# A change to a kernel

A Trainium2 kernel in raw Bass. Each change is traced through the code before it is run; then its result is given, and at the end why.

## The inputs

From the reference program:

~~~python
kernel_name = 'mk_early_fusion_d1_tok_img256_r4_139581'
~~~

The reference program's inputs, by name, type and shape:

~~~text
x: float32 [64, 64, 75, 3]
txt: float32 [64, 32, 64]
L0_tok_A: float32 [75, 75]
L0_tok_W0: float32 [3, 128]
L0_tok_b0: float32 [128]
L0_tok_g0: float32 [128]
L0_tok_be0: float32 [128]
L0_tok_m0: float32 [128]
L0_tok_v0: float32 [128]
L0_tok_W1: float32 [128, 128]
L0_tok_b1: float32 [128]
L0_tok_g1: float32 [128]
L0_tok_be1: float32 [128]
L0_tok_m1: float32 [128]
L0_tok_v1: float32 [128]
L0_tok_W2: float32 [128, 64]
L0_tok_b2: float32 [64]
L0_tok_g2: float32 [64]
L0_tok_be2: float32 [64]
L0_tok_m2: float32 [64]
L0_tok_v2: float32 [64]
L0_attn_Wq: float32 [64, 64]
L0_attn_bq: float32 [64]
L0_attn_Wk: float32 [64, 64]
L0_attn_bk: float32 [64]
L0_attn_Wv: float32 [64, 64]
L0_attn_bv: float32 [64]
L0_ffn_ln_w: float32 [64]
L0_ffn_ln_b: float32 [64]
L0_ffn_W: float32 [64, 64]
L0_ffn_b: float32 [64]
~~~

## The kernel

This version passes the check below. Parts that the changes do not touch are left out, as marked.

~~~python
from contextlib import ExitStack
import numpy as np
import concourse.bass as bass
from concourse import mybir
F32 = mybir.dt.float32
F16 = mybir.dt.float16
BF16 = mybir.dt.bfloat16
I32 = mybir.dt.int32
ALU = mybir.AluOpType
ACT = mybir.ActivationFunctionType
AX_X = mybir.AxisListType.X
RMAX = bass.bass_isa.ReduceOp.max
P = 128
B, T, V, CIN = 64, 64, 75, 3
FRAMES = B * T
C = 128
D = 64
# ... lines 18 to 20 left out
QUART = 4
GF = 5
PH = 3
PQ = 2
R = GF * V // PH
GV = GF * V
GROUPS = 205
QF = GROUPS * GF
QROWS = QF * V
# ... lines 30 to 40 stand in the diff
FW = FR * D
SPAN = [(0, 2), (1, 3), (3, 2)]
BAND0 = [0, 2 * V, 5 * V]
BANDW = 7 * V
def band_pieces():
    out = []
    for ph in range(PH):
        r = 0
        while r < R:
            flat = ph * R + r
            f, v = divmod(flat, V)
            n = min(V - v, R - r)
            out.append((ph, f, r, v, n))
# ... lines 54 to 60 stand in the diff
    def sb(name, shape, dt=F32):
        return ctx.enter_context(nc.sbuf_tensor(name, shape, dt))
    def sem(name):
        return ctx.enter_context(nc.semaphore(name))
    with ctx:
        ps = ctx.enter_context(nc.psum_tensor("ps", [P, 8, 512], F32))
        AThi = sb("AThi", [P, BANDW], F16)
        ATlo = sb("ATlo", [P, BANDW], F16)
        abar = sb("abar", [P, PH, 32])
        W0K = sb("W0K", [P, QUART, C], F16)
        W1hi = sb("W1hi", [P, C], F16)
        W1lo = sb("W1lo", [P, C], F16)
        negb1 = sb("negb1", [P, PH, C])
# ... lines 74 to 92 stand in the diff
            return ctx.enter_context(nc.sbuf_tensor(name, shape, dt))
# ... lines 94 to 101 stand in the diff
        bandc = sb("bandc", [P, 7])
        w0 = sb("w0", [P, CIN])
        w1 = sb("w1", [P, C])
        w2 = sb("w2", [P, D])
        cols = sb("cols", [P, 2, 5])
        row1 = sb("row1", [P, 5, C])
        row2 = sb("row2", [P, 5, D])
        rc = sb("rc", [P, 4, 2])
        r1 = sb("r1", [P, 4, C])
        r2 = sb("r2", [P, 4, D])
# ... lines 112 to 119 stand in the diff
        bpart = sb("bpart", [P, 3], F16)
# ... lines 121 to 134 stand in the diff
        chain = sem("vector_chain")
        id_made = sem("ident_made")
        var_ready = sem("var_ready")
        root_ready = sem("root_ready")
        max_ready = sem("max_ready")
        max_all = sem("max_all")
        stack_ready = sem("stack_ready")
        stack_t = sem("stack_transposed")
        cvec_ready = sem("cvec_ready")
        const_ready = sem("const_ready")
        abar_ready = sem("abar_ready")
# ... lines 146 to 198 stand in the diff
                              par1.rearrange("i c -> (i c)").partition_broadcast(P)).then_inc(loaded, 16)
# ... lines 200 to 230 stand in the diff
                def link(ins):
                    done[0] += 1
                    ins.then_inc(chain, 1)
                    dve.wait_ge(chain, done[0])
                def together(steps):
                    for ins in steps:
                        ins.then_inc(chain, 1)
# ... lines 238 to 259 stand in the diff
                         (r2, row2[:, 1, :], row2[:, 0, :], row2[:, 2, :], row2[:, 3, :], b2r[:]))
                together([v_.reciprocal(r[:, 2, :], r[:, 1, :]) for r, g, b, be, m, bias in folds])
                together([v_.tensor_tensor(r[:, 3, :], r[:, 2, :], r[:, 2, :], ALU.mult) for r, g, b, be, m, bias in folds])
                together([v_.tensor_tensor(r[:, 3, :], r[:, 3, :], r[:, 0, :], ALU.mult) for r, g, b, be, m, bias in folds])
                together([v_.tensor_scalar(r[:, 3, :], r[:, 3, :], -0.5, 1.5, ALU.mult, ALU.add)
                          for r, g, b, be, m, bias in folds])
                together([v_.tensor_tensor(r[:, 2, :], r[:, 2, :], r[:, 3, :], ALU.mult) for r, g, b, be, m, bias in folds])
                together([v_.tensor_tensor(r[:, 2, :], r[:, 2, :], g, ALU.mult) for r, g, b, be, m, bias in folds])
                together([v_.tensor_tensor(r[:, 3, :], b, m, ALU.subtract) for r, g, b, be, m, bias in folds])
                together([v_.tensor_tensor(r[:, 3, :], r[:, 3, :], r[:, 2, :], ALU.mult) for r, g, b, be, m, bias in folds])
                together([v_.tensor_tensor(bias, r[:, 3, :], be, ALU.add) for r, g, b, be, m, bias in folds])
                together([v_.tensor_scalar(w0[:], w0[:], rc[:, 2, 0:1], None, ALU.mult),
                          v_.tensor_tensor(w1[:], w1[:], r1[:, 2, :], ALU.mult),
# ... lines 273 to 280 stand in the diff
                link(v_.scalar_tensor_tensor(sc[:, 2:3], sc[:, 1:2], mxa[:, 2:3], mxa[:, 3:4], ALU.mult, ALU.add))
                link(v_.tensor_copy(sc[:, 3:4], mxa[:, 4:5]))
                link(v_.tensor_scalar(sc[:, 0:4], sc[:, 0:4], 1e-30, None, ALU.max))
# ... lines 284 to 379 stand in the diff
        def sem(name):
            return ctx.enter_context(nc.semaphore(name))
        ZW = GV + 3
        zst = sb("z_static", [P, 2, ZW + 1], F16)
        y0hi = sb("y0hi", [P, 2, QUART, PH * C], F16)
        y0lo = sb("y0lo", [P, 2, QUART, PH * C], F16)
# ... lines 386 to 390 left out
        zst_loaded = [sem(f"z_static_loaded{i}") for i in range(2)]
        zst_clear = sem("z_static_clear")
# ... lines 393 to 400 left out
        y1_ready = sem("y1_ready")
        y1_done = sem("y1_done")
        pooled_ready = sem("pooled_ready")
        staged = sem("staged")
        stored = [sem(f"pooled_stored{i}") for i in range(2)]
        Y0B, Z1B, Y1B = 0, 4, 6
# ... lines 407 to 424 stand in the diff
            body(LAST, 0, LAST // 2 - 1, last=True)
        def late(n, k):
            return not isinstance(n, int) or n >= k
        def pooled_rows(it):
            return pooled_dram.rearrange("(q f) c -> q f c", q=QUART)[:, bass.ds(it * GF, GF)]
        with nc.Block() as block:
# ... lines 431 to 454 stand in the diff
                    sp.wait_ge(stored[par], (GROUPS + 1 - par) // 2 * QUART * 16)
            @block.tensor
            def _(pe):
                def layer0(it, par, loads):
                    if late(it, 1):
                        pe.wait_ge(y0f_done, it * PQ)
# ... lines 461 to 467 stand in the diff
                            last = nc.tensor.matmul(ps[:, Y0B + q, ph * C:(ph + 1) * C], zst[rows, par, ph * R:ph * R + P],
                                                    W0K[rows, q, :], start=True, stop=True, skip_group_check=True)
                    last.then_inc(y0_ready, 1)
                def mix(it, par, q):
                    m = it * QUART + q
                    if q < PQ:
# ... lines 474 to 512 left out
                def body(it, par, pair, last=False):
                    for q in range(QUART):
                        mix(it, par, q)
                        if q == 1 and not last:
                            layer0(it + 1, 1 - par, pair + 2)
                        if q == QUART - 1 and late(it, 1):
                            pool_joints(it - 1, 1 - par, it * PQ + (PQ if last else PQ + 1))
                        if q >= 2:
                            layer1(it, q - 2)
                        elif late(it, 1):
                            layer1(it - 1, q + 2)
# ... lines 524 to 526 left out
                pe.wait_ge(staged, LAST)
                pool_joints(LAST, 0, GROUPS * PQ)
            @block.scalar
            def _(act):
                def y0_high(it, par, q):
                    act.wait_ge(y0_ready, it + 1)
                    nc.scalar.activation(y0hi[0:R, par, q, :], ps[0:R, Y0B + q, 0:PH * C], ACT.Relu).then_inc(y0hi_done, 1)
                def y0_whole(it, q):
                    nc.scalar.activation(y0f[0:R, q, :], ps[0:R, Y0B + q, 0:PH * C], ACT.Relu).then_inc(y0f_done, 1)
                def z1_high(it, q):
                    act.wait_ge(z1_ready, it * QUART + q + 1)
                    nc.scalar.activation(z1hi[:, q, 0:GV], ps[:, Z1B + q % 2, 0:GV],
                                         ACT.Identity).then_inc(z1hi_done, 1)
                def stage_pool(it, par, half):
# ... lines 541 to 543 left out
                    nc.scalar.activation(stage[:, par], ps[:, Y0B, PLC:PLC + C], ACT.Identity).then_inc(staged, 1)
# ... lines 545 to 548 left out
                def body(it, par, pair, last=False):
                    z1_high(it, 0)
                    z1_high(it, 1)
                    if not last:
                        y0_high(it + 1, 1 - par, 0)
                        y0_whole(it + 1, 0)
                        y0_high(it + 1, 1 - par, 1)
                    z1_high(it, 2)
                    if not last:
                        y0_whole(it + 1, 1)
                        y0_high(it + 1, 1 - par, 2)
                    z1_high(it, 3)
                    if not last:
                        y0_high(it + 1, 1 - par, 3)
                    if late(it, 1):
                        stage_pool(it - 1, 1 - par, pair)
# ... lines 565 to 567 left out
            def _(pool):
                def y0_low(it, par, q):
                    pool.wait_ge(y0f_done, it * PQ + q + 1)
                    nc.gpsimd.tensor_tensor(y0lo[0:R, par, q, :], y0f[0:R, q, :], y0hi[0:R, par, q, :],
                                            ALU.subtract).then_inc(y0lo_by_pool, 1)
                for q in range(PQ):
                    y0_low(0, 0, q)
                def body(it, par, pair, last=False):
                    if not last:
                        for q in range(PQ):
                            y0_low(it + 1, 1 - par, q)
# ... lines 579 to 585 stand in the diff
                    dve.wait_ge(y0hi_done, it * QUART + q + 1)
                    nc.vector.scalar_tensor_tensor(y0lo[0:R, par, q, :], ps[0:R, Y0B + q, 0:PH * C], 0.0,
                                                   y0hi[0:R, par, q, :], ALU.max, ALU.subtract).then_inc(y0lo_by_dve, 1)
                def z1_low(it, q):
                    dve.wait_ge(z1hi_done, it * QUART + q + 1)
                    nc.vector.tensor_tensor(z1lo[:, q, 0:GV], ps[:, Z1B + q % 2, 0:GV],
                                            z1hi[:, q, 0:GV], ALU.subtract).then_inc(z1lo_done, 1)
                def relu1(it, par, q):
                    dve.wait_ge(y1_ready, it * QUART + q + 1)
                    nc.vector.tensor_tensor(y1[0:R, par, q, :], ps[0:R, Y1B + q % 2, 0:PH * C],
                                            negb1[0:R].rearrange("p f c -> p (f c)"), ALU.max).then_inc(y1_done, 1)
                for q in range(PQ, QUART):
                    y0_low(0, 0, q)
                def body(it, par, pair, last=False):
                    z1_low(it, 0)
                    if late(it, 1):
                        relu1(it - 1, 1 - par, 2)
                    z1_low(it, 1)
                    if late(it, 1):
                        relu1(it - 1, 1 - par, 3)
                    z1_low(it, 2)
                    relu1(it, par, 0)
                    if not last:
                        y0_low(it + 1, 1 - par, 2)
                    z1_low(it, 3)
                    relu1(it, par, 1)
                    if not last:
                        y0_low(it + 1, 1 - par, 3)
# ... lines 614 to 616 left out
def fuse(nc, ps, pooled_dram, h2_dram, txt, weights, W2s, b2row, ident, out):
    with ExitStack() as keep:
# ... lines 619 to 626 left out
        ones = kept("ones_b", [P, P], BF16)
# ... lines 628 to 637 left out
def tokens(nc, ps, pooled_dram, txt, weights, W2s, b2row, ident, w4, wcol, wrow,
# ... lines 639 to 641 left out
    v_ = nc.vector
    NT = FRAMES // P
    TG = 4
    BG = 8
    with ExitStack() as ctx:
        def sb(name, shape, dt=F32):
            return ctx.enter_context(nc.sbuf_tensor(name, shape, dt))
        def sem(name):
            return ctx.enter_context(nc.semaphore(name))
# ... lines 651 to 670 left out
        var_ready = sem("var_ready2")
        root_ready = sem("root_ready2")
        with nc.Block() as block:
            @block.sync
            def _(sp):
                sp.dma_start(h[T:S], txt.rearrange("b s d -> s b d")).then_inc(txt_loaded, 16)
                for g in range(NT // TG):
                    src = pooled_dram[g * TG * P:(g + 1) * TG * P, :].rearrange("(n p) c -> p n c", p=P)
                    sp.dma_start(parts[:, g * TG:(g + 1) * TG], src).then_inc(parts_loaded[g], 16)
            @block.scalar
            def _(act):
# ... lines 682 to 688 left out
                for g in range(NT // TG):
                    act.wait_ge(turned, g + 1)
                    nc.scalar.activation(pooledT[:, g * TG * P:(g + 1) * TG * P], ps[:, g % 2, :],
                                         ACT.Identity).then_inc(turned_out, 1)
                act.wait_ge(var_ready, 1)
                nc.scalar.activation(st[:, 2, :], st[:, 1, :], ACT.Sqrt).then_inc(root_ready, 1)
            @block.vector
            def _(dve):
                done = [0]
                def link(ins):
                    done[0] += 1
                    ins.then_inc(chain, 1)
                    dve.wait_ge(chain, done[0])
# ... lines 702 to 724 left out
                def finish(g):
                    dve.wait_ge(tok_ready, g + 1)
                    v_.tensor_tensor(h[0:T, g * BG:(g + 1) * BG, :],
                                     ps[0:T, 2 + g % 2, :].rearrange("p (b d) -> p b d", b=BG),
                                     b2row[0:T].rearrange("p (one d) -> p one d", one=1).to_broadcast([T, BG, D]),
                                     ALU.add).then_inc(tok_done, 1)
# ... lines 731 to 741 left out
                v_.tensor_tensor(st[:, 0, :], bs[:, :, 1], bs[:, :, 4], ALU.add).then_inc(chain, 1)
                v_.tensor_tensor(st[:, 5, :], bs[:, :, 2], bs[:, :, 5], ALU.add).then_inc(chain, 1)
# ... lines 744 to 748 left out
                v_.tensor_scalar(st[:, 1, :], st[:, 5, :], 1.0 / D, EPS, ALU.mult, ALU.add).then_inc(var_ready, 1)
                dve.wait_ge(root_ready, 1)
# ... lines 751 to 788 left out
def attention(nc, ps, h2_dram, h2r, h2_loaded, ident, wq, wk, wv, bqk, bvrow, h, mean, rstd):
    v_ = nc.vector
# ... lines 791 to 794 left out
    with ExitStack() as ctx:
        def sb(name, shape, dt=F32):
            return ctx.enter_context(nc.sbuf_tensor(name, shape, dt))
        def sem(name):
            return ctx.enter_context(nc.semaphore(name))
# ... lines 800 to 834 left out
        def steps(eng, body):
            for t in range(4):
                body(t, lambda lag, t=t: t - lag >= 0)
            with eng.Fori(4, NG) as t:
                body(t, lambda lag: True)
            for t in range(NG, NG + 4):
                body(t, lambda lag, t=t: t - lag < NG)
        def grp(g, n=GB):
            return bass.ds(g * n, n)
        with nc.Block() as block:
            @block.sync
            def _(sp):
                ready = 0
                for c in range(FCH):
                    need = -(-(c + 1) * P * FR // (GB * S))
                    with sp.Fori(ready, need) as g:
                        sp.wait_ge(h2_done, g + 1)
                        sp.dma_start(h2_dram.rearrange("(b s) d -> s b d", s=S)[:, grp(g)], h2[:, grp(g)]).then_inc(stored, 16)
                    sp.wait_ge(stored, need * 16)
                    if c >= 1:
                        sp.wait_ge(h2_loaded, c * 16)
                    sp.dma_start(h2r[:, c, :], h2_dram.rearrange("(c p n) d -> c p (n d)", c=FCH, p=P)[c]).then_inc(h2_loaded, 16)
                    ready = need
            @block.gpsimd
            def _(pool):
                def body(t, on):
                    if on(0):
                        g = t
                        if not isinstance(g, int) or g >= 1:
                            pool.wait_ge(hn_ready, g)
                        nc.gpsimd.tensor_tensor(hc[:], h[:, grp(g), :], spread(mean[:, grp(g)], S, GB),
                                                ALU.subtract).then_inc(centred, 1)
                        pool.wait_ge(centred, g + 1)
                        if not isinstance(g, int) or g >= 1:
                            pool.wait_ge(hT_ready, g)
                        nc.gpsimd.tensor_tensor(hn[:], hc[:], spread(rstd[:, grp(g)], S, GB), ALU.mult).then_inc(hn_ready, 1)
                    if on(4):
                        g = t - 4
                        pool.wait_ge(av_done, g + 1)
                        nc.gpsimd.tensor_tensor(h2[:, grp(g), :], h2[:, grp(g), :], h[:, grp(g), :],
                                                ALU.add).then_inc(h2_done, 1)
# ... lines 876 to 930 left out
            def _(act):
                def body(t, on):
                    if on(3):
                        g = t - 3
                        act.wait_ge(prT_ready, g + 1)
                        nc.scalar.activation(prT[:].rearrange("p b s -> p (b s)"), ps[0:S, PT, 0:GB * S],
                                             ACT.Identity).then_inc(prT_done, 1)
                    if on(1):
                        g = t - 1
                        act.wait_ge(qk_ready, g + 1)
                        for i, o in enumerate((qT, kT)):
                            nc.scalar.activation(o[:].rearrange("p g s -> p (g s)"), ps[:, QK, i * GP * S:(i + 1) * GP * S],
                                                 ACT.Identity, bias=bqk[:, i:i + 1]).then_inc(qk_done, 1)
                    if on(0):
                        g = t
                        act.wait_ge(hT_ready, g + 1)
                        nc.scalar.activation(hT[:].rearrange("p g s -> p (g s)"), ps[:, HT, 0:GP * S],
                                             ACT.Identity).then_inc(hT_done, 1)
                    if on(2):
# ... lines 950 to 953 left out
                        nc.scalar.activation(pr[:].rearrange("p b s -> p (b s)"), dif[:].rearrange("p b s -> p (b s)"),
                                             ACT.Exp, scale=SCALE).then_inc(exp_done, 1)
                steps(act, body)
            @block.vector
            def _(dve):
                def body(t, on):
# ... lines 960 to 965 left out
                    if on(2):
# ... lines 967 to 969 left out
                        v_.tensor_reduce(top[:].rearrange("p (i j) -> p i j", i=2), scores, AX_X, ALU.max).then_inc(top_done, 1)
                    if on(3):
                        g = t - 3
                        dve.wait_ge(exp_done, g + 1)
                        v_.tensor_reduce(den[:, grp(g)].rearrange("p (j i) -> p i j", i=2), pr[:].rearrange("p (i j) s -> p i j s", i=2),
                                         AX_X, ALU.add).then_inc(den_done, 1)
                    if on(2):
# ... lines 977 to 980 left out
                        v_.tensor_tensor(dif[:].rearrange("p (i j) s -> p i j s", i=2), scores,
                                         top[:].rearrange("p (i j one) -> p i j one", i=2, one=1).to_broadcast([S, 2, GP, S]),
                                         ALU.subtract).then_inc(dif_done, 1)
                    if on(1):
                        g = t - 1
                        dve.wait_ge(val_ready, g + 1)
                        v_.tensor_tensor(val[:, grp(g), :], ps[0:S, VB, 0:GB * D].rearrange("p (b d) -> p b d", d=D),
                                         bvrow[0:S].rearrange("p (one d) -> p one d", one=1).to_broadcast([S, GB, D]),
                                         ALU.add).then_inc(val_done, 1)
                    if on(3):
                        g = t - 3
                        dve.wait_ge(den_done, g + 1)
                        v_.reciprocal(inv[:, grp(g)], den[:, grp(g)]).then_inc(inv_done, 1)
                steps(dve, body)
def feed_forward(nc, ps, h2, h2_loaded, ident, wf, pct, ones, brow, out):
    v_ = nc.vector
# ... lines 997 to 1002 left out
    with ExitStack() as ctx:
        def sb(name, shape, dt=F32):
            return ctx.enter_context(nc.sbuf_tensor(name, shape, dt))
        def sem(name):
            return ctx.enter_context(nc.semaphore(name))
# ... lines 1008 to 1045 left out
        def steps(eng, body, before=None):
            for s in range(CH):
                if before:
                    before(s)
                body(s, s, lambda lag, s=s: s - lag >= 0)
            with eng.Fori(1, ITERS) as it:
                for c in range(CH):
                    body(it * CH + c, c, lambda lag: True)
            for s in range(N, N + LAG):
                body(s, s - N, lambda lag, s=s: 0 <= s - lag < N)
# ... lines 1056 to 1058 left out
        with nc.Block() as block:
            @block.sync
            def _(sp):
                for c in range(CH):
                    sp.wait_ge(out_done, c + 1)
                    sp.dma_start(out_rows[c], h2[:, c, :]).then_inc(stored, 16)
                sp.wait_ge(stored, CH * 16)
            @block.gpsimd
            def _(pool):
# ... lines 1068 to 1073 left out
                def first(c):
# ... lines 1075 to 1080 left out
                def body(s, c, on):
                    if on(2):
                        n, b = s - 2, c % 2
                        pool.wait_ge(parts_done, 2 * n + 2)
                        if late(n, 2):
                            pool.wait_ge(gn_done, n - 1)
                        inverse_roots(s2, q2, var, rs, b, n, var_done, rs_done)
# ... lines 1088 to 1091 left out
                def body(s, c, on):
                    if on(0):
                        act.wait_ge(x_ready, s + 1)
                        if late(s, 2):
                            act.wait_ge(y_ready, s - 1)
                        nc.scalar.activation(th[:, c % 2, :], ps[:, c, :], ACT.Tanh).then_inc(th_done, 1)
                    if on(1):
                        n, cn = s - 1, (c - 1) % CH
                        act.wait_ge(y_ready, n + 1)
                        if late(n, NG):
                            act.wait_ge(gn_done, n - NG + 1)
                        nc.scalar.activation(g_[:, cn % NG].rearrange("p r d -> p (r d)"), ps[:, cn, :],
                                             ACT.Silu).then_inc(g_done, 1)
                    if on(4):
                        n, b = s - 4, c % 2
                        act.wait_ge(gT_ready, n + 1)
                        if late(n, 2):
                            act.wait_ge(x_ready, n - 2 + CH + 1)
                        nc.scalar.activation(gT[:, b, :], ps[:, TB + b, :], ACT.Identity).then_inc(gT_done, 1)
                steps(act, body)
            @block.tensor
            def _(pe):
                def first(c):
# ... lines 1115 to 1140 left out
            def _(dve):
# ... lines 1142 to 1163 left out
                def first(c):
# ... lines 1165 to 1198 left out
def kernel(**inputs):
# ... lines 1200 to 1203 left out
    x_v = frames.reshape(QUART, ZK, ZF, GF, V, CIN).transpose(4, 1, 0, 3, 5, 2).reshape(V, ZK, QUART * GF * CIN * ZF)
# ... lines 1205 to 1230 left out
~~~

## The check

Each version is built for the chip and then run in the instruction-level simulator with its race detector on. The run must end, and the outputs must be finite and agree with the reference within bounds. A version can fail by a data race, a semaphore race, a deadlock, NaN or inf, wrong values, a read of memory that it has not written, or a refusal by the build. The simulator fills memory that was never written with NaN and refuses most reads of bytes that still belong to an earlier tile. The race detector takes semaphore waits and drains, with what follows from them, as order. Queue order serves between TensorE's matmuls and transposes, except in the row-tile case below; on another engine it does not order a compute instruction's write after an earlier compute instruction's read, whatever the distance. It also counts as data races, when nothing orders them, two engines on one PSUM bank and 32-partition quadrant, reads included; two matmuls from different row tiles of one tiling mode into one bank and quadrant; and two Pool instructions in which different Q7 cores both read or both write the same 16 partitions, the cores being counted from each operand's start partition. A wait on an engine's compute instruction covers its earlier compute instructions. Most reads of SBUF or PSUM bytes last written under another tensor's name are refused, padding included.

## Change 1, to the kernel above

~~~diff
--- before.py
+++ after.py
@@ -30,11 +30,6 @@
 ZF = 41
 ZK = GROUPS // ZF
 ZN = ZK * QUART
-ZROWS = ZF * GV
-ZPAD = P - R
-ZCOLS = (QROWS + ZPAD + 1) // 2 * 2
-REGIONS = [(0, 2), (2, 4), (4, 5)]
-XLOADS = 3
 ITERS = 30
 FCH = 6
 FR = B * S // P // FCH
@@ -54,7 +49,7 @@
             r += n
     return out
 def build(nc, x_v, txt, AT, A, W0T, W1, W2, par01, par1, par2, weights, out):
-    zs = nc.dram_tensor("z_parts", [ZK, QUART, 2, CIN, ZROWS], F16, kind="Internal").ap()
+    zs = nc.dram_tensor("z_rows", [QUART, 2, CIN, GROUPS, GV], F16, kind="Internal").ap()
     h2_dram = nc.dram_tensor("h2_rows", [B * S, D], F32, kind="Internal").ap()
     pooled_dram = nc.dram_tensor("pooled_rows", [QUART * QF, C], F32, kind="Internal").ap()
     ctx = ExitStack()
@@ -74,19 +69,14 @@
         W2s = sb("W2s", [P, D])
         b2row = sb("b2row", [P, D])
         ident = sb("ident", [P, P])
-        z_loaded = [sem("z_near_loaded"), sem("z_far_loaded")]
-        with nc.sbuf_tensor("zk", [P, ZCOLS], F16) as zk:
-            setup(nc, ps, x_v, AT, A, W0T, W1, W2, par01, par1, par2, zs, zk, z_loaded,
+        z_stored = sem("z_stored")
+        with nc.sbuf_tensor("zp", [P, ZN, 2, GV], F16) as zp:
+            setup(nc, ps, x_v, AT, A, W0T, W1, W2, par01, par1, par2, zs, zp, z_stored,
                   AThi, ATlo, abar, W0K, W1hi, W1lo, negb1, W2s, b2row, ident)
-            tokenise(nc, ps, zs, zk, z_loaded, pooled_dram, AThi, ATlo, abar, W0K, W1hi, W1lo, negb1)
+            tokenise(nc, ps, zs, z_stored, pooled_dram, AThi, ATlo, abar, W0K, W1hi, W1lo, negb1)
         fuse(nc, ps, pooled_dram, h2_dram, txt, weights, W2s, b2row, ident, out)
-def load_region(sp, zk, zs, i, done):
-    k0, k1 = REGIONS[i]
-    for q in range(QUART):
-        for r0 in (32 * q, 32 * q + 6):
-            sp.dma_start(zk[r0:r0 + 6, k0 * ZROWS:k1 * ZROWS].rearrange("r (k e) -> r k e", e=ZROWS),
-                         zs[k0:k1, q].rearrange("k w c e -> (w c) k e")).then_inc(done, 16)
-def setup(nc, ps, x_v, AT, A, W0T, W1, W2, par01, par1, par2, zs, zk, z_loaded,
+ZSTORES = CIN + 1
+def setup(nc, ps, x_v, AT, A, W0T, W1, W2, par01, par1, par2, zs, zp, z_stored,
           AThi, ATlo, abar, W0K, W1hi, W1lo, negb1, W2s, b2row, ident):
     with ExitStack() as ctx:
         def sb(name, shape, dt=F32):
@@ -94,8 +84,9 @@
         def sem(name):
             return ctx.enter_context(nc.semaphore(name))
         XW = QUART * GF * CIN * ZF
-        XP = V * ZK // XLOADS
-        xs = sb("xs", [P, 2, XW])
+        ZP = CIN * ZF
+        xs = sb("xs", [V, ZK, XW])
+        zf = sb("z_whole", [P, ZN, GV])
         at = sb("at", [V, V])
         a_rows = sb("a_rows", [V, V])
         band = sb("band", [P, BANDW])
@@ -112,8 +103,8 @@
         bc = sb("bc", [P, 2])
         b1r = sb("b1r", [P, C])
         b2r = sb("b2r", [P, D])
-        mx = sb("mx", [P, 8])
-        mxa = sb("mxa", [P, 8])
+        mx = sb("mx", [P, 5 + ZK])
+        mxa = sb("mxa", [P, 5 + ZK])
         sc = sb("sc", [P, 16])
         stack = sb("stack", [P, P])
         part = sb("part", [P, 2, CIN], F16)
@@ -121,14 +112,12 @@
         ones = sb("ones", [P, P])
         acol = sb("acol", [V, 2])
         cvec = sb("cvec", [P, P])
-        SLOTS = 4
+        sz = sb("sz", [P, 1])
         BANKS = 7
-        zp = sb("zp", [P, SLOTS, 2, GV + 1], F16)
-        sz = sb("sz", [P, 1])
         loaded = sem("params_loaded")
-        x_loaded = [sem(f"x_loaded{i}") for i in range(2)]
+        x_loaded = [sem(f"x_loaded{k}") for k in range(ZK)]
         x_reduced = sem("x_reduced")
-        ones_filled = sem("ones_filled")
+        pool_filled = sem("pool_filled")
         band_clear = sem("band_clear")
         at_loaded = sem("at_loaded")
         band_loaded = sem("band_loaded")
@@ -146,53 +135,34 @@
         asum_ready = sem("asum_ready")
         sz_ready = sem("sz_ready")
         z_ready = sem("z_product_ready")
+        zf_done = sem("z_whole_done")
         zhi_done = sem("z_hi_done")
         zlo_done = sem("z_lo_done")
-        z_stored = [sem(f"z_stored{i}") for i in range(SLOTS)]
+        w_scaled = sem("w_scaled")
+        hi_made = sem("constant_hi_made")
         pieces = band_pieces()
         NPAR = 7
-        EARLY = REGIONS[0][1] * QUART
+        def slab(t, k):
+            return t[0:ZP, k * QUART:(k + 1) * QUART]
         with nc.Block() as block:
             @block.sync
             def _(sp):
-                def load_x(j):
-                    if j < XLOADS:
-                        src = x_v.rearrange("v k w -> (v k w)").rearrange("(i p w) -> i p w", i=XLOADS, w=XW)[j]
-                        dst = xs[0:XP, j % 2, :]
-                    else:
-                        src = x_v[:, j - XLOADS]
-                        dst = xs[0:V, j % 2, :]
-                    sp.dma_start(dst, src).then_inc(x_loaded[j % 2], 16)
-                load_x(0)
-                load_x(1)
-                sp.wait_ge(band_clear, 1)
-                for ph, f, r, v, n in pieces:
-                    c0 = BAND0[ph] + (f - SPAN[ph][0]) * V
-                    sp.dma_start(band[r:r + n, c0:c0 + V], AT[v:v + n, :]).then_inc(band_loaded, 16)
-                for j in range(2, XLOADS + 2):
-                    sp.wait_ge(x_reduced, j - 1)
-                    load_x(j)
                 for k in range(ZK):
-                    for q in range(QUART):
-                        n = k * QUART + q
-                        sp.wait_ge(zhi_done, n + 1)
-                        sp.wait_ge(zlo_done, n + 1)
-                        sp.dma_start(zs[k, q].rearrange("w c (f e) -> (c f) w e", f=ZF),
-                                     zp[0:CIN * ZF, n % SLOTS, :, 0:GV]).then_inc(z_stored[n % SLOTS], 16)
-                    if k + 2 < ZK:
-                        load_x(XLOADS + k + 2)
-                    if k + 1 == REGIONS[0][1]:
-                        sp.wait_ge(ones_filled, 1)
-                        for slot in z_stored:
-                            sp.wait_ge(slot, EARLY // SLOTS * 16)
-                        load_region(sp, zk, zs, 0, z_loaded[0])
-                for slot in z_stored:
-                    sp.wait_ge(slot, ZN // SLOTS * 16)
+                    sp.dma_start(xs[:, k, :], x_v[:, k]).then_inc(x_loaded[k], 16)
+                for k in range(ZK):
+                    sp.wait_ge(zhi_done, k + 1)
+                    sp.wait_ge(zlo_done, k + 1)
+                    f0, even, units = k * ZF, ZF - 1, slice(k * QUART, (k + 1) * QUART)
+                    for c in range(CIN):
+                        sp.dma_start(zs[:, :, c, f0:f0 + even].rearrange("q w f e -> f q w e"),
+                                     zp[c * ZF:c * ZF + even, units]).then_inc(z_stored, 16)
+                    sp.dma_start(zs[:, :, :, f0 + even].rearrange("q w c e -> c q w e"),
+                                 zp[even:ZP:ZF, units]).then_inc(z_stored, 16)
             @block.scalar
             def _(act):
+                act.dma_start(at[:], AT).then_inc(at_loaded, 16)
                 act.dma_start(cols[:], par01).then_inc(loaded, 16)
                 act.dma_start(w0[:], W0T).then_inc(loaded, 16)
-                act.dma_start(at[:], AT).then_inc(at_loaded, 16)
                 act.dma_start(a_rows[:], A).then_inc(loaded, 16)
                 act.dma_start(w1[:], W1).then_inc(loaded, 16)
                 act.dma_start(row1[:].rearrange("p i c -> p (i c)"),
@@ -200,31 +170,46 @@
                 act.dma_start(row2[:].rearrange("p i c -> p (i c)"),
                               par2.rearrange("i c -> (i c)").partition_broadcast(P)).then_inc(loaded, 16)
                 act.dma_start(w2[:], W2).then_inc(loaded, 16)
-                act.wait_ge(var_ready, 3)
-                nc.scalar.activation(rc[:, 1, :], rc[:, 0, :], ACT.Sqrt).then_inc(root_ready, 1)
-                nc.scalar.activation(r1[:, 1, :], r1[:, 0, :], ACT.Sqrt).then_inc(root_ready, 1)
-                nc.scalar.activation(r2[:, 1, :], r2[:, 0, :], ACT.Sqrt).then_inc(root_ready, 1)
+                def z_whole(n):
+                    act.wait_ge(z_ready, n + 1)
+                    nc.scalar.activation(zf[0:ZP, n, :], ps[0:ZP, n % BANKS, 0:GV], ACT.Identity).then_inc(zf_done, 1)
+                def roots():
+                    act.wait_ge(var_ready, 3)
+                    nc.scalar.activation(rc[:, 1, :], rc[:, 0, :], ACT.Sqrt).then_inc(root_ready, 1)
+                    nc.scalar.activation(r1[:, 1, :], r1[:, 0, :], ACT.Sqrt).then_inc(root_ready, 1)
+                    nc.scalar.activation(r2[:, 1, :], r2[:, 0, :], ACT.Sqrt).then_inc(root_ready, 1)
+                roots()
+                for n in range(ZN):
+                    z_whole(n)
+                act.wait_ge(zf_done, ZN)
                 act.wait_ge(sz_ready, 1)
-                for n in range(ZN):
-                    act.wait_ge(z_ready, n + 1)
-                    if n >= SLOTS:
-                        act.wait_ge(z_stored[n % SLOTS], n // SLOTS * 16)
-                    nc.scalar.activation(zp[0:CIN * ZF, n % SLOTS, 0, 0:GV], ps[0:CIN * ZF, n % BANKS, 0:GV],
-                                         ACT.Identity, scale=sz[0:CIN * ZF, :]).then_inc(zhi_done, 1)
+                def z_high(k):
+                    nc.scalar.activation(slab(zp, k)[:, :, 0, :], slab(zf, k), ACT.Identity,
+                                         scale=sz[0:ZP, :]).then_inc(zhi_done, 1)
+                z_high(0)
+                act.wait_ge(w_scaled, 1)
+                nc.scalar.activation(AThi[:], band[:], ACT.Identity, scale=sc[:, 4:5]).then_inc(hi_made, 1)
+                z_high(1)
+                nc.scalar.activation(W1hi[:], w1[:], ACT.Identity, scale=sc[:, 7:8]).then_inc(hi_made, 1)
+                for k in range(2, ZK):
+                    z_high(k)
             @block.gpsimd
             def _(pool):
+                pool.memset(band[:], 0.0).then_inc(band_clear, 1)
                 pool.memset(ident[:], 0.0).then_inc(id_made, 1)
                 pool.wait_ge(id_made, 1)
                 pool.affine_select(out=ident[:], in_=ident[:], compare_op=ALU.not_equal, fill=1.0, base=0,
                                    pattern=[[-1, P]], channel_multiplier=1).then_inc(id_made, 1)
-                two = float(np.array([1.0, 1.0], np.float16).view(np.float32)[0])
-                zk2 = zk[:].bitcast(F32)
-                for i, (k0, k1) in enumerate(REGIONS):
-                    if i == len(REGIONS) - 1:
-                        pool.wait_ge(max_ready, 1)
-                        pool.partition_all_reduce(mxa[:], mx[:], P, RMAX).then_inc(max_all, 1)
-                    end = ZCOLS if k1 == ZK else k1 * ZROWS
-                    pool.memset(zk2[:, k0 * ZROWS // 2:end // 2], two).then_inc(ones_filled, 1)
+                pool.wait_ge(band_clear, 1)
+                for ph, f, r, v, n in pieces:
+                    c0 = BAND0[ph] + (f - SPAN[ph][0]) * V
+                    pool.dma_start(band[r:r + n, c0:c0 + V], AT[v:v + n, :]).then_inc(band_loaded, 16)
+                pool.memset(ones[:], 1.0).then_inc(pool_filled, 1)
+                pool.memset(stack[:], 0.0).then_inc(pool_filled, 1)
+                pool.memset(abar[:], 0.0).then_inc(pool_filled, 1)
+                pool.memset(W0K[:], 0.0).then_inc(pool_filled, 1)
+                pool.wait_ge(max_ready, 1)
+                pool.partition_all_reduce(mxa[:], mx[:], P, RMAX).then_inc(max_all, 1)
             @block.vector
             def _(dve):
                 done = [0]
@@ -238,22 +223,18 @@
                     done[0] += len(steps)
                     dve.wait_ge(chain, done[0])
                 v_ = nc.vector
-                v_.memset(band[:], 0.0).then_inc(band_clear, 1)
+                def x_max(k):
+                    dve.wait_ge(x_loaded[k], 16)
+                    v_.tensor_reduce(mx[0:V, 5 + k:6 + k], xs[:, k, :], AX_X, ALU.max,
+                                     apply_absolute_value=True).then_inc(x_reduced, 1)
                 link(v_.memset(mx[:], 0.0))
-                link(v_.memset(ones[:], 1.0))
-                link(v_.memset(stack[:], 0.0))
-                link(v_.memset(abar[:], 0.0))
-                link(v_.memset(W0K[:], 0.0))
-                for j in range(XLOADS):
-                    dve.wait_ge(x_loaded[j % 2], (j // 2 + 1) * 16)
-                    v_.tensor_reduce(mx[0:XP, 5 + j:6 + j], xs[0:XP, j % 2, :], AX_X, ALU.max,
-                                     apply_absolute_value=True).then_inc(x_reduced, 1)
-                dve.wait_ge(x_reduced, XLOADS)
-                link(v_.tensor_reduce(mx[0:XP, 1:2], mx[0:XP, 5:5 + XLOADS], AX_X, ALU.max))
+                for k in range(2):
+                    x_max(k)
                 dve.wait_ge(loaded, NPAR * 16)
                 v_.tensor_scalar(rc[:, 0, :], cols[:, :, 4], EPS, None, ALU.add).then_inc(var_ready, 1)
                 v_.tensor_scalar(r1[:, 0, :], row1[:, 4, :], EPS, None, ALU.add).then_inc(var_ready, 1)
                 v_.tensor_scalar(r2[:, 0, :], row2[:, 4, :], EPS, None, ALU.add).then_inc(var_ready, 1)
+                x_max(2)
                 dve.wait_ge(root_ready, 3)
                 folds = ((rc, cols[:, :, 1], cols[:, :, 0], cols[:, :, 2], cols[:, :, 3], bc[:]),
                          (r1, row1[:, 1, :], row1[:, 0, :], row1[:, 2, :], row1[:, 3, :], b1r[:]),
@@ -273,8 +254,23 @@
                           v_.tensor_tensor(w2[:], w2[:], r2[:, 2, :], ALU.mult)])
                 together([v_.tensor_reduce(mx[0:V, 0:1], a_rows[:], AX_X, ALU.add, apply_absolute_value=True),
                           v_.tensor_reduce(mx[:, 2:3], w0[:], AX_X, ALU.add, apply_absolute_value=True),
-                          v_.tensor_reduce(mx[:, 3:4], bc[:, 0:1], AX_X, ALU.max, apply_absolute_value=True)])
-                v_.tensor_reduce(mx[:, 4:5], w1[:], AX_X, ALU.max, apply_absolute_value=True).then_inc(max_ready, 1)
+                          v_.tensor_reduce(mx[:, 3:4], bc[:, 0:1], AX_X, ALU.max, apply_absolute_value=True),
+                          v_.tensor_reduce(mx[:, 4:5], w1[:], AX_X, ALU.max, apply_absolute_value=True)])
+                x_max(3)
+                dve.wait_ge(at_loaded, 16)
+                dve.wait_ge(pool_filled, 4)
+                link(v_.tensor_reduce(acol[:, 0:1], at[:], AX_X, ALU.add))
+                v_.tensor_scalar(acol[:, 1:2], acol[:, 0:1], 1.0 / V, None, ALU.mult).then_inc(abar_ready, 1)
+                dve.wait_ge(band_loaded, len(pieces) * 16)
+                link(v_.tensor_reduce(bandc[:], band[:].rearrange("p (f u) -> p f u", u=V), AX_X, ALU.add))
+                at_col = 0
+                for ph in range(PH):
+                    f0, n = SPAN[ph]
+                    v_.tensor_scalar(abar[:, ph, f0:f0 + n], bandc[:, at_col:at_col + n], 1.0 / V, None, ALU.mult)
+                    at_col += n
+                x_max(4)
+                dve.wait_ge(x_reduced, ZK)
+                v_.tensor_reduce(mx[0:V, 1:2], mx[0:V, 5:5 + ZK], AX_X, ALU.max).then_inc(max_ready, 1)
                 dve.wait_ge(max_all, 1)
                 link(v_.tensor_copy(sc[:, 0:1], mxa[:, 0:1]))
                 link(v_.tensor_tensor(sc[:, 1:2], mxa[:, 1:2], mxa[:, 0:1], ALU.mult))
@@ -284,96 +280,78 @@
                 link(v_.reciprocal(sc[:, 8:12], sc[:, 0:4]))
                 link(v_.tensor_scalar(sc[:, 4:8].bitcast(I32), sc[:, 8:12].bitcast(I32), 0x7F800000, None,
                                       ALU.bitwise_and))
-                link(v_.tensor_scalar(sc[:, 4:5], sc[:, 4:5], 2.0 ** 7, None, ALU.mult))
-                link(v_.tensor_scalar(sc[:, 5:7], sc[:, 5:7], 2.0 ** 8, None, ALU.mult))
-                link(v_.tensor_scalar(sc[:, 7:8], sc[:, 7:8], 2.0 ** 4, None, ALU.mult))
+                together([v_.tensor_scalar(sc[:, 4:5], sc[:, 4:5], 2.0 ** 7, None, ALU.mult),
+                          v_.tensor_scalar(sc[:, 5:7], sc[:, 5:7], 2.0 ** 8, None, ALU.mult),
+                          v_.tensor_scalar(sc[:, 7:8], sc[:, 7:8], 2.0 ** 4, None, ALU.mult)])
                 v_.tensor_copy(sz[:], sc[:, 5:6]).then_inc(sz_ready, 1)
-                link(v_.reciprocal(sc[:, 12:13], sc[:, 5:6]))
+                dve.wait_ge(sz_ready, 1)
+                v_.reciprocal(sc[:, 12:13], sc[:, 5:6]).then_inc(w_scaled, 1)
+                dve.wait_ge(w_scaled, 1)
+                def z_low(k):
+                    dve.wait_ge(zhi_done, k + 1)
+                    v_.scalar_tensor_tensor(slab(zp, k)[:, :, 1, :], slab(zf, k), sz[0:ZP, :], slab(zp, k)[:, :, 0, :],
+                                            ALU.mult, ALU.subtract).then_inc(zlo_done, 1)
                 link(v_.tensor_tensor(sc[:, 12:13], sc[:, 12:13], sc[:, 6:7], ALU.mult))
                 link(v_.tensor_tensor(sc[:, 13:14], sc[:, 4:5], sc[:, 6:7], ALU.mult))
                 link(v_.tensor_tensor(sc[:, 13:14], sc[:, 13:14], sc[:, 7:8], ALU.mult))
                 link(v_.reciprocal(sc[:, 14:15], sc[:, 13:14]))
-                def z_low(n):
-                    dve.wait_ge(zhi_done, n + 1)
-                    if n >= SLOTS:
-                        dve.wait_ge(z_stored[n % SLOTS], n // SLOTS * 16)
-                    v_.scalar_tensor_tensor(zp[0:CIN * ZF, n % SLOTS, 1, 0:GV], ps[0:CIN * ZF, n % BANKS, 0:GV],
-                                            sz[0:CIN * ZF, :], zp[0:CIN * ZF, n % SLOTS, 0, 0:GV],
-                                            ALU.mult, ALU.subtract).then_inc(zlo_done, 1)
-                for n in range(EARLY):
-                    z_low(n)
-                dve.wait_ge(band_loaded, len(pieces) * 16)
-                link(v_.tensor_reduce(bandc[:], band[:].rearrange("p (f u) -> p f u", u=V), AX_X, ALU.add))
-                at_col = 0
-                for ph in range(PH):
-                    f0, n = SPAN[ph]
-                    v_.tensor_scalar(abar[:, ph, f0:f0 + n], bandc[:, at_col:at_col + n], 1.0 / V, None, ALU.mult)
-                    at_col += n
-                z_low(EARLY + 0)
-                link(v_.tensor_scalar(band[:], band[:], sc[:, 4:5], None, ALU.mult))
-                z_low(EARLY + 1)
-                link(v_.tensor_copy(AThi[:], band[:]))
-                z_low(EARLY + 2)
-                link(v_.tensor_tensor(ATlo[:], band[:], AThi[:], ALU.subtract))
-                z_low(EARLY + 3)
-                link(v_.tensor_scalar(w1[:], w1[:], sc[:, 7:8], None, ALU.mult))
-                link(v_.tensor_copy(W1hi[:], w1[:]))
-                z_low(EARLY + 4)
-                link(v_.tensor_tensor(W1lo[:], w1[:], W1hi[:], ALU.subtract))
-                z_low(EARLY + 5)
-                for ph in range(PH):
-                    link(v_.tensor_scalar(negb1[:, ph, :], b1r[:], sc[:, 13:14], -1.0, ALU.mult, ALU.mult))
-                z_low(EARLY + 6)
                 link(v_.tensor_scalar(w0[:], w0[:], sc[:, 12:13], None, ALU.mult))
-                z_low(EARLY + 7)
+                z_low(0)
                 link(v_.tensor_copy(part[:, 0, :], w0[:]))
                 link(v_.tensor_tensor(part[:, 1, :], w0[:], part[:, 0, :], ALU.subtract))
-                z_low(EARLY + 8)
                 link(v_.tensor_tensor(bc[:, 0:1], bc[:, 0:1], sc[:, 6:7], ALU.mult))
                 for i in range(3):
                     link(v_.tensor_copy(bpart[:, i:i + 1], bc[:, 0:1]))
                     link(v_.tensor_tensor(bc[:, 0:1], bc[:, 0:1], bpart[:, i:i + 1], ALU.subtract))
-                    z_low(EARLY + 9 + i)
+                quads = stack[:].rearrange("p (q r) -> p q r", q=QUART)
                 for i, src in enumerate((part[:, 0, :], part[:, 0, :], part[:, 1, :], part[:, 1, :], bpart[:])):
                     v_.tensor_copy(stack[:].rearrange("p (q r) -> p q r", q=QUART)[:, :, 3 * i:3 * i + 3],
                                    src.rearrange("p (one r) -> p one r", one=1).to_broadcast([P, QUART, 3])).then_inc(stack_ready, 1)
-                dve.wait_ge(at_loaded, 16)
-                link(v_.tensor_reduce(acol[:, 0:1], at[:], AX_X, ALU.add))
-                v_.tensor_scalar(acol[:, 1:2], acol[:, 0:1], 1.0 / V, None, ALU.mult).then_inc(abar_ready, 1)
+                z_low(1)
                 dve.wait_ge(asum_ready, 1)
                 link(v_.tensor_copy(sc[:, 15:16], ps[:, BANKS, 0:1]))
                 link(v_.tensor_tensor(sc[:, 15:16], sc[:, 15:16], bc[:, 1:2], ALU.mult))
                 v_.tensor_copy(cvec[:], sc[:, 15:16].to_broadcast([P, P])).then_inc(cvec_ready, 1)
+                dve.wait_ge(hi_made, 1)
+                v_.scalar_tensor_tensor(ATlo[:], band[:], sc[:, 4:5], AThi[:], ALU.mult, ALU.subtract)
+                dve.wait_ge(hi_made, 2)
+                v_.scalar_tensor_tensor(W1lo[:], w1[:], sc[:, 7:8], W1hi[:], ALU.mult, ALU.subtract)
+                for ph in range(PH):
+                    v_.tensor_scalar(negb1[:, ph, :], b1r[:], sc[:, 13:14], -1.0, ALU.mult, ALU.mult)
+                z_low(2)
+                dve.wait_ge(const_ready, 1)
                 dve.wait_ge(stack_t, 1)
                 for q in range(QUART):
                     v_.tensor_copy(W0K[32 * q:32 * q + 32, q, :], ps[32 * q:32 * q + 32, BANKS, C:2 * C])
-                dve.wait_ge(const_ready, 1)
-                link(v_.tensor_tensor(b2row[:], ps[:, BANKS, D:2 * D], b2r[:], ALU.add))
-                link(v_.tensor_scalar(W2s[:], w2[:], sc[:, 14:15], None, ALU.mult))
+                v_.tensor_tensor(b2row[:], ps[:, BANKS, D:2 * D], b2r[:], ALU.add)
+                v_.tensor_scalar(W2s[:], w2[:], sc[:, 14:15], None, ALU.mult)
+                for k in range(3, ZK):
+                    z_low(k)
             @block.tensor
             def _(pe):
                 pe.wait_ge(at_loaded, 16)
                 def mix_input(n):
                     k, q = divmod(n, QUART)
-                    j = XLOADS + k
-                    pe.wait_ge(x_loaded[j % 2], (j // 2 + 1) * 16)
+                    if q == 0:
+                        pe.wait_ge(x_loaded[k], 16)
                     if n >= BANKS:
-                        pe.wait_ge(zlo_done, n - BANKS + 1)
+                        pe.wait_ge(zf_done, n - BANKS + 1)
                     for s in range(GF):
-                        at_ = (q * GF + s) * CIN * ZF
-                        last = nc.tensor.matmul(ps[0:CIN * ZF, n % BANKS, s * V:(s + 1) * V],
-                                                xs[0:V, j % 2, at_:at_ + CIN * ZF], at[:], start=True, stop=True)
+                        at_ = (q * GF + s) * ZP
+                        last = nc.tensor.matmul(ps[0:ZP, n % BANKS, s * V:(s + 1) * V],
+                                                xs[:, k, at_:at_ + ZP], at[:],
+                                                start=True, stop=True)
                     last.then_inc(z_ready, 1)
                 for n in range(ZN):
                     mix_input(n)
                 pe.wait_ge(abar_ready, 1)
                 nc.tensor.matmul(ps[:, BANKS, 0:1], ones[0:V, :], acol[:, 1:2], start=True, stop=True).then_inc(asum_ready, 1)
+                pe.wait_ge(stack_ready, 5)
+                pe.wait_ge(id_made, 2)
                 pe.wait_ge(cvec_ready, 1)
                 nc.tensor.matmul(ps[:, BANKS, D:2 * D], cvec[:], w2[:], start=True, stop=True).then_inc(const_ready, 1)
-                pe.wait_ge(stack_ready, 5)
-                pe.wait_ge(id_made, 2)
                 nc.tensor.transpose(ps[:, BANKS, C:2 * C], stack[:], ident[:]).then_inc(stack_t, 1)
-def tokenise(nc, ps, zs, zk, z_loaded, pooled_dram, AThi, ATlo, abar, W0K, W1hi, W1lo, negb1):
+def tokenise(nc, ps, zs, z_stored, pooled_dram, AThi, ATlo, abar, W0K, W1hi, W1lo, negb1):
     with ExitStack() as ctx:
         def sb(name, shape, dt=F32):
             return ctx.enter_context(nc.sbuf_tensor(name, shape, dt))
@@ -407,18 +385,10 @@
         DQ = QUART - PQ
         PLC = PH * C
         LAST = GROUPS - 1
-        NEAR = (REGIONS[0][1] * ZF - 3) // 2
-        def steps(eng, body, cut=None):
+        def steps(eng, body):
             for it in range(3):
                 body(it, it % 2, (it - 1) // 2)
-            first = 1
-            if cut:
-                first = cut[0]
-                with eng.Fori(1, first) as k:
-                    body(k * 2 + 1, 1, k)
-                    body(k * 2 + 2, 0, k)
-                cut[1]()
-            with eng.Fori(first, LAST // 2 - 1) as k:
+            with eng.Fori(1, LAST // 2 - 1) as k:
                 body(k * 2 + 1, 1, k)
                 body(k * 2 + 2, 0, k)
             body(LAST - 1, 1, LAST // 2 - 1)
@@ -431,24 +401,26 @@
             @block.sync
             def _(sp):
                 def fetch(it, par):
-                    sp.dma_start(zst[:, par, 0:GV], zk[:, bass.ds(it * GV, GV)]).then_inc(zst_loaded[par], 16)
+                    src = zs[:, :, :, bass.ds(it, 1)].rearrange("q w c one e -> q (w c) (one e)")
+                    for q in range(QUART):
+                        for r0 in (32 * q, 32 * q + 2 * CIN):
+                            sp.dma_start(zst[r0:r0 + 2 * CIN, par, 0:GV], src[q]).then_inc(zst_loaded[par], 16)
                 def store(it, par):
                     sp.wait_ge(staged, it + 1)
                     for q in range(QUART):
                         sp.dma_start(pooled_rows(it)[q], stage[32 * q:32 * q + GF, par]).then_inc(stored[par], 16)
-                for i in range(1, len(REGIONS)):
-                    load_region(sp, zk, zs, i, z_loaded[1])
-                sp.wait_ge(z_loaded[0], QUART * 2 * 16)
                 sp.wait_ge(zst_clear, 1)
+                sp.wait_ge(z_stored, ZSTORES * 16)
                 fetch(0, 0)
                 fetch(1, 1)
+                sp.wait_ge(z_stored, ZK * ZSTORES * 16)
                 def body(it, par, pair, last=False):
                     if not isinstance(it, int) or it + 2 <= LAST:
                         sp.wait_ge(y0_ready, it + 1)
                         fetch(it + 2, par)
                     if late(it, 2):
                         store(it - 2, par)
-                steps(sp, body, (NEAR, lambda: sp.wait_ge(z_loaded[1], (len(REGIONS) - 1) * QUART * 2 * 16)))
+                steps(sp, body)
                 store(LAST - 1, 1)
                 store(LAST, 0)
                 for par in range(2):
@@ -461,7 +433,7 @@
                         pe.wait_ge(y0lo_by_dve, it * DQ)
                     if late(it, 3):
                         pe.wait_ge(staged, it - 2)
-                    pe.wait_ge(zst_loaded[par], loads * 16)
+                    pe.wait_ge(zst_loaded[par], loads * (2 * QUART * 16))
                     for ph in range(PH):
                         for q in range(QUART):
                             rows = slice(32 * q, 32 * q + 32)
@@ -579,7 +551,7 @@
                 steps(pool, body)
             @block.vector
             def _(dve):
-                nc.vector.memset(zst[:, :, GV:ZW + 1], 0.0).then_inc(zst_clear, 1)
+                nc.vector.memset(zst[:], 1.0).then_inc(zst_clear, 1)
                 nc.vector.memset(z1hi[:, :, GV:PH * P], 0.0)
                 nc.vector.memset(z1lo[:, :, GV:PH * P], 0.0)
                 def y0_low(it, par, q):
~~~

### Trace

1. Hunks in diff order.
- Constants: `ZROWS`, `ZPAD`, `ZCOLS`, `REGIONS`, `XLOADS` removed.
- `zs` becomes `[QUART, 2, CIN, GROUPS, GV]`.
- Outer `zk` is replaced by `zp` `[P, ZN, 2, GV]`. One `z_stored` replaces the two `z_loaded`, `load_region` is gone, and `ZSTORES = 4`.
- Setup buffers: `xs` `[75, 5, 2460]`, new `zf`, `mx`/`mxa` 10 wide, slots gone.
- Semaphores: `x_loaded[k]`, `pool_filled`, `zf_done`, `w_scaled`, `hi_made`.
- SP: 5 loads, then 4 stores for each k, with no final wait.
- Act: PSUM to `zf`, slab highs, `AThi`, `W1hi`.
- Pool: band memset and band DMAs, four memsets, all-reduce.
- Vector: reordered maxima, slab lows, fused low parts.
- PE: reuse gated by `zf_done`; waits of the const matmul and transpose reordered.
- Tokenise: `steps` loses `cut`; `fetch` is 8 DMAs from `zs`; waits on `z_stored`; `zst` memset 1.0.

2. Space. `zk` was 76878*2 = 153756 B per partition. `zp` is 20*2*375*2 = 30000 B, `zf` is 30000 B, and `xs` is 49200 B against 19680 B. The total shrinks, so space closes.

3. Inputs and maxima. Each `x_loaded[k]` receives one DMA and is waited at 16. `link(v_.memset(mx[:], 0.0))` precedes every column write. `x_max` runs for k = 0, 1, 2, 3, 4, filling columns 5 to 9; `dve.wait_ge(x_reduced, ZK)` precedes the final reduce. `max_ready` sits on that last reduce, and a wait on it covers the earlier writes of columns 0, 2, 3, 4. `loaded` still gets 7 DMAs (cols, w0, a_rows, w1, row1, row2, w2) and is waited only at its total.

4. Pool. Can band DMAs beat the memset? `pool.wait_ge(band_clear, 1)` closes that. `ones`, `stack`, `abar`, `W0K` are covered by `dve.wait_ge(pool_filled, 4)` before Vector touches `abar`. PE reads `ones` after `abar_ready`, which follows that wait. Vector reads `band` after all of `band_loaded`. All these operands are SBUF, as GpSimd needs.

5. First product. n=0..6 use banks 0..6. At n=7, `pe.wait_ge(zf_done, 1)` follows act's read of bank 0; n=19 waits for 13. Act needs `var_ready` 3 first, which Vector gives after `loaded`, whose DMAs act already issued, so no cycle. Vector no longer reads banks 0 to 6 here. Stationary `xs[:, k, at_:at_ + ZP]` is 75x123 and the output is 123 partitions by 375 columns, 1500 B of one bank.

6. Slabs. Act waits `zf_done` 20 and `sz_ready`, then writes zp half 0. Vector's `z_low(k)` waits `zhi_done` k+1; act's completion covers its earlier `zf` writes. Vector's own `sz` is covered by `dve.wait_ge(sz_ready, 1)`. Shapes are 123x4x375 on both sides. The two SBUF tensor inputs both start at partition 0, so the quadrant hazard does not apply.

7. Could act and Vector deadlock? Act: `z_high(0)`, wait `w_scaled`, `AThi`, `z_high(1)`, `W1hi`, then 2..4. Vector increments `w_scaled` before `z_low(0)`, and needs `hi_made` only after `z_low(1)`. PE reaches `asum_ready` after all 20 products and `abar_ready`, both earlier. `cvec_ready` follows `asum_ready`, and PE then releases `const_ready` and `stack_t`. Every wait is served.

8. Values of the fused parts. `band` and `w1` are no longer scaled in place; `ATlo` and `W1lo` apply the same `sc` columns inside `scalar_tensor_tensor`. Act reads columns 4 and 7 of `sc` while Vector writes 12 to 15: disjoint bytes. `abar` uses unscaled band, as before.

9. Bank 7. Vector's read of column 0 precedes `cvec_ready`, which PE awaits before the next bank 7 write. Vector waits both `const_ready` and `stack_t` before reading, so it never reads under the transpose. Outputs left without an increment (`abar` slices, `ATlo`, `W1lo`, `negb1`, `W0K`, `W2s`, `b2row`) precede `z_low(4)`, whose completion SP awaits.

10. Stores. For k=0, c=0 the source is `zp[0:40, 0:4]`, 40x4x2x375, and the destination is permuted to f,q,w,e: same shape. The last store takes partitions 40, 81, 122, giving c=0,1,2 of f=40. For k=4, f0=164 and the last row is 204, inside 205. Every group is written. The partition step lies in dim 0, where the Trainium skill's DMA rules want it.

11. Fetch. `src[q]` is 6x375, rows in (w c) order, placed at 32q and 32q+6. That matches stack rows 0 to 11, and memset 1.0 supplies ones for bias rows 12 to 14. Rows 15 to 31 meet zero weights. Columns 375 to 377 now hold 1.0 but feed only output rows 125 to 127, while readers take `0:R`. `zst_clear` precedes the fetches. Eight DMAs give 128 per fetch, matching `loads * (2 * QUART * 16)`. `fetch(it + 2, par)` follows `y0_ready` it+1, itself after that parity's count was met, so `zst_loaded` never mixes two fetches.

12. `z_stored`. SP issues 4 DMAs for k=0, 4 for k=1, up to k=4: 20 DMAs, 320 in all, on one semaphore. The gates between batches are `sp.wait_ge(zhi_done, k + 1)` and `sp.wait_ge(zlo_done, k + 1)`, which concern compute, not completion of earlier stores. The old per-slot final waits are removed and nothing printed replaces them before tokenise. Then comes `sp.wait_ge(z_stored, ZSTORES * 16)`, a wait for 64, before `fetch(0, 0)` and `fetch(1, 1)`.

13. Can 64 be met without batch 0? By then all 20 stores are issued. The Trainium skill's DMA page says a semaphore counts engines that finish independently, completion is not FIFO per issuing engine, and with several DMAs in flight on one semaphore an early increment of a later DMA can fill the count. It adds that the HWDGE sequencer writes 16-k at once when only k engines are used. A 40-partition store has k=10 (6 immediate); a 3-partition one has k=3 (13 immediate). Per batch that is 3*6+13 = 31 early counts, 155 over five batches, already above 64. So 64 proves nothing about groups 0 and 1, and increments of batches 1 to 4 can meet it.

14. Does a later wait repair it? `sp.wait_ge(z_stored, ZK * ZSTORES * 16)` names the full total and is sound, but stands after the first two fetches. A block boundary would help only if it drained DMA completions; no printed line says so, and the removed code waited explicitly at that place.

15. Setup closes on space, order, shapes and liveness, and the fetch layout is right. The remaining fault is the partial count of 64 on a semaphore with 320 outstanding, present on every schedule because no order between batches exists. It also leaves the `zs` read of the first fetches unordered, but the ambiguous wait comes before that read. The forecast is a semaphore race, with a data race on `zs` as the next likely label.

Verdict before the run: it fails with a semaphore race (chance of passing: 12 in 100).

### Result

The version failed with a semaphore race.

~~~text
SemaphoreRace: SP (I-486) waits for semaphore $100 z_stored >= 64, which can be met by SP (I-59) (incremented it to 16), SP (I-60) (incremented it to 32), SP (I-61) (incremented it to 48), SP (I-62) (incremented it to 64) and also by SP (I-83) (incremented it to 272), SP (I-84) (incremented it to 288), SP (I-85) (incremented it to 304), SP (I-86) (incremented it to 320): on hardware the wait may pass after either.
~~~

## Trying a fix

Steps 12 and 13 found this fault: SP (I-486) waits for `z_stored` >= 64, meant for batch 0 (I-59 to I-62), yet batch 4 (I-83 to I-86) increments the same semaphore. Batch 0 needs its own semaphore; both full counts then identify their stores.

~~~diff
--- before.py
+++ after.py
@@ -70,5 +70,5 @@
         b2row = sb("b2row", [P, D])
         ident = sb("ident", [P, P])
-        z_stored = sem("z_stored")
+        z_stored = [sem("z_near_stored"), sem("z_far_stored")]
         with nc.sbuf_tensor("zp", [P, ZN, 2, GV], F16) as zp:
             setup(nc, ps, x_v, AT, A, W0T, W1, W2, par01, par1, par2, zs, zp, z_stored,
@@ -156,7 +156,7 @@
                     for c in range(CIN):
                         sp.dma_start(zs[:, :, c, f0:f0 + even].rearrange("q w f e -> f q w e"),
-                                     zp[c * ZF:c * ZF + even, units]).then_inc(z_stored, 16)
+                                     zp[c * ZF:c * ZF + even, units]).then_inc(z_stored[min(k, 1)], 16)
                     sp.dma_start(zs[:, :, :, f0 + even].rearrange("q w c e -> c q w e"),
-                                 zp[even:ZP:ZF, units]).then_inc(z_stored, 16)
+                                 zp[even:ZP:ZF, units]).then_inc(z_stored[min(k, 1)], 16)
             @block.scalar
             def _(act):
@@ -411,8 +411,8 @@
                         sp.dma_start(pooled_rows(it)[q], stage[32 * q:32 * q + GF, par]).then_inc(stored[par], 16)
                 sp.wait_ge(zst_clear, 1)
-                sp.wait_ge(z_stored, ZSTORES * 16)
+                sp.wait_ge(z_stored[0], ZSTORES * 16)
                 fetch(0, 0)
                 fetch(1, 1)
-                sp.wait_ge(z_stored, ZK * ZSTORES * 16)
+                sp.wait_ge(z_stored[1], (ZK - 1) * ZSTORES * 16)
                 def body(it, par, pair, last=False):
                     if not isinstance(it, int) or it + 2 <= LAST:
~~~

The near semaphore receives exactly four increments of 16 and is awaited at 64; the far one receives sixteen and is awaited at 256. Groups 0 and 1 lie in batch 0, and later fetches follow both waits. One semaphore is added, no SBUF. The remaining risk is a fault that the race hid, such as an ordering or value fault in the reordered setup or the eight-DMA fetch; the printed waits make that less likely than a pass. Chance of passing: 82 in 100.

The patched version passed the check.

The run confirms the patch in the simulator; the patched version was not run on a chip. It cures the fault: 64 on `z_stored[0]` is now the full total of batch 0, whose groups 0 and 1 the first two fetches read. Later stores may still be in flight during those fetches, so the overlap that the change added stays. The cost is one semaphore. No other printed place needs the same repair.

## Why change 1 failed

By the message, and by the Trainium skill's page "DMA: Bandwidth & Descriptors", a partial total does not identify which in-flight DMA landed. Before the change, each slot's next store waited, through `zhi_done`, for its earlier one to land, and SP awaited every slot's issued total before the early load. A chip is exposed too (not run): early engine counts could let the fetches read `zs` before batch 0 lands.

The trace in hindsight. The forecast was right: step 12 found the shared count and step 13 decided it, with the arithmetic of 155 early counts above 64. Step 14 left open whether the block boundary drains DMAs; the message shows that the checker found nothing there that singled out the first four stores. Step 15's second fault, the possible early read of `zs`, has the same cause, and the wait on `z_stored[0]` in the patched version removes it.

To carry over. When a change puts several batches of DMAs on one semaphore and waits for the first batch's share, check whether each later batch is issued only after that wait, or only after the first batch has landed. If a later batch is held back by neither, the first batch's share does not show that the first batch landed; the full total, or a semaphore of the first batch's own, does.
